# A change to a kernel

A Trainium2 kernel in raw Bass. Each change is traced through the code before it is run; then its result is given, and at the end why.

## The inputs

From the reference program:

~~~python
kernel_name = 'mk_vit_tower_d1_tok_img256_r4_731083'
~~~

The reference program's inputs, by name, type and shape:

~~~text
x: float32 [64, 1, 224, 224]
L0_tok_weight: float32 [1600, 64]
L0_tok_bias: float32 [64]
L0_attn_w_qkv: float32 [192, 64]
L0_attn_b_qkv: float32 [192]
L0_attn_w_proj: float32 [64, 64]
L0_attn_b_proj: float32 [64]
L0_attn_scale: float32 []
L0_attn_riem_scale: float32 []
L0_attn_grassman_scale: float32 []
L0_attn_bn_gamma: float32 [24]
L0_attn_bn_beta: float32 [24]
L0_attn_bn_mean: float32 [24]
L0_attn_bn_var: float32 [24]
L0_attn_conv_w: float32 [8, 24]
L0_attn_conv_b: float32 [8]
L0_ffn_router_w1: float32 [64, 32]
L0_ffn_router_b1: float32 [32]
L0_ffn_router_w2: float32 [32, 6]
L0_ffn_router_b2: float32 [6]
L0_ffn_expert_w1: float32 [6, 64, 64]
L0_ffn_expert_b1: float32 [6, 64]
L0_ffn_expert_w2: float32 [6, 64, 64]
L0_ffn_expert_b2: float32 [6, 64]
L0_ffn_expert_w3: float32 [6, 64, 64]
L0_ffn_expert_b3: float32 [6, 64]
~~~

## The kernel

This version passes the check below. Parts that the changes do not touch are left out, as marked.

~~~python
from contextlib import ExitStack
import concourse.bass as bass
from concourse import mybir
B, IMG = 64, 224
PH, PW, SH, SW = 64, 25, 64, 12
NH = (IMG - PH) // SH + 1
NW = (IMG - PW) // SW + 1
N = NH * NW
C, H = 64, 8
D = C // H
E, RH = 6, 32
EPS = 1e-5
PAIRS = B // 2
COLS = PAIRS * N
GROUPS = 4
GP = PAIRS // GROUPS
GN = GP * N
# ... lines 18 to 21 left out
QM = (QB + 1) * NI
XW = SW * (NW - 1) + PW
SP = GP // 2
SN = SP * N
STEPS = 2 * GROUPS
STRIPS = SP * NH
PER = NW + 2
RAWS, ROWS = 3, 2
XG = STRIPS * PER * SW
HS = STRIPS // 2
EN = HS * NW
# ... lines 33 to 39 stand in the diff
TT = 2 * N
T2 = PAIRS // 2
BP = PAIRS // 2
BT = T2 // 2
EW = 2 * E
ROUTE_LOGITS = 3
ROUTE_TOP = ROUTE_LOGITS + 3 + 3 * (E - 1) + 2
ROUTE_ALL = ROUTE_TOP + 9
def _columns():
    at, where = 0, {}
    for name, n in [("tok", TOK), ("vec", 32),
                    ("ident", 128), ("eye64", 64), ("center", 128), ("avg", 128), ("headmask", H), ("eye8", D * D),
                    ("wq", 128), ("wk", 128), ("wv_a", C), ("wv_b", C),
                    ("conv", 3 * HI), ("wproj", 128), ("wr1", 2 * RH), ("wr2", 2 * E), ("b3", 128), ("erow", EW),
                    ("w1", 3 * 128), ("w2", 3 * 128), ("w3", 3 * C)]:
# ... lines 55 to 62 left out
def vit_tower_kernel(nc, x, wpack, out):
# ... lines 64 to 69 left out
    with ExitStack() as ctx:
# ... lines 71 to 73 left out
        bank = [PS[:, 512 * i:512 * (i + 1)] for i in range(8)]
# ... lines 75 to 81 left out
        def tap(u, r):
            a = (0 if u % 2 == r else TOK) + (u // 2) * C
            return taps[64 * r:64 * r + 64, a:a + C]
# ... lines 85 to 92 left out
        KBD = sb("kbd", [128, PAIRS * 2 * N])
        VBD = sb("vbd", [128, PAIRS * H * 2 * (D + 1)])
        xc = sb("centered", [128, 2 * GN])
        sq = sb("square", [128, 2 * GN])
        var_eps = sb("var_eps", [TT, 2 * GROUPS * 8])
        rstd = sb("rstd", [TT, 2 * GROUPS * 8])
        minus_half = sb("minus_half", [128, 8])
        tokens_qk = sb("tokens_qk", [128, 2 * 4 * 128])
        grams_0 = sb("grams_0", [128, 8 * C + D * 32])
# ... lines 102 to 109 left out
        w3s = sb("w3_swapped", [128, 3 * C])
        b2s = sb("b2_swapped", [128, 3])
        wt = sb("weights_t", [2 * EW, 2 * GN], f32r)
        erows = sb("erows", [2 * EW, EW * C], f32r)
        kbd = KBD[:, :].rearrange("p (a k n) -> p a k n", a=PAIRS, k=2)
        vbd = VBD[:, :].rearrange("p (a h g d) -> p a h g d", a=PAIRS, h=H, g=2)
# ... lines 116 to 126 left out
        gmask = [grams_0[:, u * 4 * C:(u + 1) * 4 * C] for u in range(2)]
        cgram = grams_0[:, 8 * C:8 * C + D * 32]
# ... lines 129 to 141 left out
        osb = part(0, T2 * 2 * C)
# ... lines 143 to 152 left out
        NR = 2 * E * BT
        rt = [part(1, NR) for _ in range(7)]
        r1 = [part(1, 2 * BT) for _ in range(4)]
        outt = [part(1, GN) for _ in range(2)]
        S = {n: ctx.enter_context(nc.semaphore(n)) for n in """
            w_embed w_rest w_late pix0 pix1 pix2 pix3 pix4 pix5 pix6 pix7 taps_done sort_v sort_a raw_pads embed gelu_done prep prep_pow
            half_s xc_done sq_done cen_mm var_mm eps_s pow_s bc_mm xn_done
            zero_vbd zero_bdm pads
            q_mm k_mm q_done k_done kbd_k tok_tr v_mm qk_tok_done v_tok_done
            gram_mm gmask_done cgram_done atop_cp atop_mm g_mm aug_done elim pivots qr_pow lu linv_done sel_mm
            mstep z_mm ik_cp sel_cp z_cp bd_done kp_mm kp_done cvec_mm cvec
# ... lines 164 to 181 left out
        def to_phases(eng, copy, e, lo, hi, done):
# ... lines 183 to 185 left out
            if g >= ROWS:
                eng.wait_ge(S["embed"], g - ROWS + 1)
            src = raw(e).rearrange("p (s c u) -> p u s c", s=2, u=SW)
            copy(phases(g)[:, lo:hi, :, k, :], src[:, lo:hi]).then_inc(S[done], 1)
        def norm_parts(buf, g, tag=""):
            a = (GROUPS * (tag == "2") + g) * 8
            return buf[:, a:a + 8]
        @block.sync
        def _(sp):
            early = COL["wproj"][0]
            sp.dma_start(taps[:, 0:TOK], wpack[:, 0:TOK]).then_inc(S["w_embed"], 16)
            for e in range(STEPS):
# ... lines 198 to 201 left out
                for s in range(2):
                    b0 = s * PAIRS + e * SP
# ... lines 204 to 208 left out
                if e == 3:
                    sp.dma_start(W[:, 0:early - TOK], wpack[:, TOK:early]).then_inc(S["w_rest"], 16)
            sp.dma_start(W[:, early - TOK:], wpack[:, early:NCOLS]).then_inc(S["w_late"], 16)
            for g in range(GROUPS):
                sp.wait_ge(S["tiles_out"], g + 1)
                tiles = osb[0:TT, g * 4 * 2 * C:(g + 1) * 4 * 2 * C].rearrange("p (t h c) -> p h t c", h=2, c=C)
# ... lines 215 to 218 left out
            sp.wait_ge(S["stored"], 16 * 2 * GROUPS)
        @block.gpsimd
        def _(pool):
# ... lines 222 to 251 left out
            def keys(b):
                for g in (2 * b, 2 * b + 1):
                    pool.wait_ge(S["k_done"], g + 1)
                    pool.tensor_copy(kbd[:, g * GP:(g + 1) * GP, 0, :],
                                     k_sb[:, gcols(g)].rearrange("p (a n) -> p a n", n=N)).then_inc(S["kbd_k"], 1)
            def block_queries(s, u, wait):
                if wait:
                    pool.wait_ge(S["dots"], s - 1)
                qv = q_sb[:, ds(s * N, QB * NI)].rearrange("p (c i) -> p c i", i=NI)
                pool.tensor_tensor(qbd[u][:, :].rearrange("p (c h i) -> p c h i", c=QB, h=H),
                                   qv.unsqueeze(2).to_broadcast([128, QB, H, NI]),
                                   w("headmask").unsqueeze(1).unsqueeze(3).to_broadcast([128, QB, H, NI]),
                                   ALU.mult).then_inc(S["qbd_ready"], 1)
            def second_products():
                pool.wait_ge(S["sel_cp"], 1)
                pool.wait_ge(S["z_mm"], 1)
# ... lines 268 to 283 left out
            def second_blocks():
# ... lines 285 to 288 left out
                for g in range(2):
                    for half in range(2):
                        r = slice(64 * half, 64 * half + 64)
                        dst = bdm[r, g * GP * 128:(g + 1) * GP * 128].rearrange("p (a c) -> p a c", c=128)
                        pool.tensor_tensor(dst[:, :, 64 * half:64 * half + 64].rearrange("p a (h c) -> p a h c", c=D),
                                           z[r, g * GP:(g + 1) * GP, :].unsqueeze(2).to_broadcast([64, GP, H, D]),
                                           w("headmask")[r].unsqueeze(1).unsqueeze(3).to_broadcast([64, GP, H, D]),
                                           ALU.mult).then_inc(S["bd_done"], 1)
            inverse_std(0)
            inverse_std(1)
            first_eight(0)
            pool.wait_ge(S["atop_cp"], 2)
            keys(0)
            pool.wait_ge(S["kbd_k"], 2)
            pool.wait_ge(S["sort_v"], SHARED_STEPS)
            pool.wait_ge(S["sort_a"], ALL_SORTS)
# ... lines 305 to 319 stand in the diff
                    for k in range(2):
                        for i in range(2):
                            pool.tensor_copy(er_[:, i, :, k, :],
                                             we[:, i, :, k if i == 0 else 1 - k].unsqueeze(2).to_broadcast([2 * EW, 3, C]))\
                                .then_inc(S["erows_done"], 1)
                    pool.wait_ge(S["erows_done"], 4)
                elif s == 12:
                    second_products()
                elif s == 14:
                    second_blocks()
                    pool.wait_ge(S["bd_done"], 8)
                elif s == 25:
# ... lines 332 to 335 left out
        def steady(step, lo, hi):
            for s in range(lo, hi):
                step(s, s % 2, True)
        @block.scalar
        def _(act):
            def squares_ln(g):
# ... lines 342 to 344 left out
                nc.scalar.activation(slot(sq, g), bank[2][:, 0:GN], ACT.Square).then_inc(S["sq_done"], 1)
# ... lines 346 to 350 left out
            def center(g):
                if g >= 2:
                    act.wait_ge(S["xn_done"], g - 1)
                nc.scalar.activation(slot(xc, g), bank[2][:, 0:GN], ACT.Copy).then_inc(S["xc_done"], 1)
# ... lines 355 to 362 left out
            def gelu(g):
                act.wait_ge(S["w_rest"], 16)
                act.wait_ge(S["embed"], g + 1)
                for r in range(2):
                    src = embed_bank(g, r)[:, 0:2 * EN].rearrange("p (e a j) -> p e a j", e=2, j=NW)
                    dst = h_sb[:, gcols(g)].rearrange("p (e a i j) -> p e a i j", e=2, a=SP, i=NH)
                    nc.scalar.activation(dst[:, :, :, r, :], src[:, :, 0:SP, :], ACT.Gelu,
                                         bias=vec("tok_bias")).then_inc(S["gelu_done"], 1)
                    nc.scalar.activation(dst[:, :, 2 * r:2 * r + 2, 2, :], src[:, :, SP:HS, :], ACT.Gelu,
                                         bias=vec("tok_bias")).then_inc(S["gelu_done"], 1)
            def queries(g):
                act.wait_ge(S["q_mm"], g + 1)
                nc.scalar.activation(q_sb[:, gcols(g)], bank[4][:, 0:GN], ACT.Identity,
                                     bias=vec("bq")).then_inc(S["q_done"], 1)
            def keys(g):
                act.wait_ge(S["k_mm"], g + 1)
                nc.scalar.activation(k_sb[:, gcols(g)], bank[5][:, 0:GN], ACT.Identity,
                                     bias=vec("bk")).then_inc(S["k_done"], 1)
            def value_tokens(g):
                act.wait_ge(S["zero_vbd"], 3)
                act.wait_ge(S["v_mm"], g + 1)
# ... lines 384 to 390 stand in the diff
                if t >= 2:
                    act.wait_ge(S["gram_mm"], t - 1)
                nc.scalar.activation(qk_tok[t % 2], bank[4 + t % 2][0:64 + N, :], ACT.Copy).then_inc(S["qk_tok_done"], 1)
            def grass_keys(b):
                for g in (2 * b, 2 * b + 1):
                    act.wait_ge(S["kp_mm"], g + 1)
                    nc.scalar.activation(kbd[:, g * GP:(g + 1) * GP, 1, :],
                                         bank[KEY_BANKS[b][g % 2]][:, 0:GN].rearrange("p (a n) -> p a n", n=N),
                                         ACT.Copy).then_inc(S["kp_done"], 1)
            act.wait_ge(S["w_embed"], 16)
            nc.scalar.activation(taps[0:64, TOK:2 * TOK], taps[64:128, 0:TOK], ACT.Copy).then_inc(S["taps_done"], 1)
# ... lines 402 to 407 left out
            sort(5)
            gelu(1)
            queries(0)
            squares_ln(1)
            center(1)
            qk_tokens(0)
            qk_tokens(1)
            sort(6)
            queries(1)
            sort(7, 0)
            qk_tokens(2)
# ... lines 419 to 427 stand in the diff
            gelu(3)
            queries(2)
            keys(2)
            squares_ln(3)
# ... lines 432 to 442 stand in the diff
                act.wait_ge(S["dots"], s + 1)
                src = bank_pair(0, 128, 8 * N)
                e = er[u][:, 0:8 * N].rearrange("p (g c n) -> p g c n", g=2, n=N)
                r = er[u][:, 8 * N:24 * N].rearrange("p (g c) -> p g c", g=2)
                nc.scalar.activation(e, src.rearrange("p g (c k n) -> p g c k n", k=2, n=N)[:, :, :, 0, :],
                                     ACT.Copy).then_inc(S["sq3"], 1)
                nc.scalar.activation(r, src, ACT.Square).then_inc(S["sq3"], 1)
            def exponentials(s, u, wait):
                act.wait_ge(S["sub_s"], s + 1)
                if wait:
                    act.wait_ge(S["tr_s"], s - 1)
# ... lines 454 to 463 left out
            def heads_out(s):
                act.wait_ge(S["ot_s"], s + 1)
                if s + 1 < PAIRS:
# ... lines 467 to 469 left out
            def step(s, u, steady=False):
                if steady or 3 <= s < PAIRS + 3:
                    keys_out(s - 3, 1 - u, steady or s >= 5)
                if steady or 2 <= s < PAIRS + 2:
                    exponentials(s - 2, u, steady or s >= 4)
                if steady or s >= 5:
                    heads_out(s - 5)
                if steady or s < PAIRS:
                    squares(s, u, steady or s >= 2)
# ... lines 479 to 517 left out
                if g >= 2:
                    act.wait_ge(S["third"], 3 * (g - 1))
                lo, hi = slice(0, 64), slice(64, 128)
                a, b = h2[2 * (g % 2)], h2[2 * (g % 2) + 1]
                cols = slice(j * GN, (j + 1) * GN)
                nc.scalar.activation(a[lo, cols], bank[2][lo, 0:GN], ACT.Relu, bias=vec(f"b2_{j}")[lo]).then_inc(S["h2a_done"], 1)
                nc.scalar.activation(a[hi, cols], bank[3][hi, 0:GN], ACT.Relu, bias=vec(f"b2_{j}")[hi]).then_inc(S["h2a_done"], 1)
                if m < SHARED:
                    nc.scalar.activation(b[hi, cols], bank[2][hi, 0:GN], ACT.Relu, bias=b2s[hi, j:j + 1]).then_inc(S["h2b_act"], 1)
            def tiles_out(g):
                act.wait_ge(S["out_tr"], g + 1)
                nc.scalar.activation(osb[0:TT, g * 8 * C:(g + 1) * 8 * C], output_bank(g)[0:TT, 0:8 * C],
# ... lines 530 to 538 stand in the diff
            nc.scalar.activation(iqk, bank[6][:, 0:256], ACT.Copy).then_inc(S["sel_cp"], 1)
            steady(step, 11, 13)
            act.wait_ge(S["z_mm"], 2)
            nc.scalar.activation(zcols, bank[7][:, 0:D * BP], ACT.Copy).then_inc(S["z_cp"], 1)
            steady(step, 13, 15)
            grass_keys(1)
            steady(step, 15, 18)
            swap_halves()
            steady(step, 18, 20)
            for s in range(20, PAIRS + 5):
                step(s, s % 2)
                if s == 21:
                    squares_ln2(0)
                    squares_ln2(1)
                elif s == 26:
                    router_hidden(0)
                elif s == 27:
                    router_logits(0)
                elif s == 28:
                    router_exp(0, 0)
                elif s == 30:
                    router_exp(0, 1)
                elif s == 32:
                    weights_out(0)
                elif s == PAIRS + 2:
                    hidden_first(0)
                elif s == PAIRS + 3:
# ... lines 566 to 597 left out
        def _(dve):
# ... lines 599 to 610 left out
            def variance_eps(g, var_bank, tag=""):
                dve.wait_ge(S[f"var{tag}_mm"], g + 1)
                nc.vector.tensor_scalar(norm_parts(var_eps, g, tag), bank[var_bank][0:TT, 500:508], EPS, None,
                                        ALU.add).then_inc(S[f"eps{tag}_s"], 1)
            def scale_ln(g):
                dve.wait_ge(S["bc_mm"], g + 1)
                dve.wait_ge(S["xc_done"], g + 1)
                nc.vector.tensor_tensor(n_sb[:, gcols(g)], slot(xc, g), bank[3][:, 0:GN], ALU.mult).then_inc(S["xn_done"], 1)
# ... lines 619 to 626 left out
            def gram_blocks(t):
                dve.wait_ge(S["gram_mm"], t // 2 + 1)
                if t >= 2:
                    dve.wait_ge(S["cgram_done"], t - 1)
                if t == BT:
                    dve.wait_ge(S["g_mm"], 1)
                gm = gmask[t % 2].rearrange("p (a h d) -> p a h d", a=4, h=H)
                nc.vector.tensor_tensor(gm, bank[GRAM_BANKS[t % 2]][:, 0:4 * C].rearrange("p (a h d) -> p a h d", a=4, d=D),
                                        w("headmask").unsqueeze(1).unsqueeze(3).to_broadcast([128, 4, H, D]),
                                        ALU.mult).then_inc(S["gmask_done"], 1)
                dve.wait_ge(S["gmask_done"], t + 1)
                nc.vector.tensor_reduce(cgram.rearrange("p (d a) -> p a d", d=D)[:, 4 * (t % BT):4 * (t % BT) + 4, :],
                                        gm.rearrange("p a h d -> p a d h"), AX, ALU.add).then_inc(S["cgram_done"], 1)
# ... lines 640 to 647 left out
            def qr_load(b):
                if b == 0:
                    dve.wait_ge(S["w_rest"], 16)
# ... lines 651 to 700 left out
                                        sg.rearrange("p (h d) -> p h d", h=4).unsqueeze(3).to_broadcast([128, 4, D, D]),
                                        ALU.mult).then_inc(S["linv_done"], 1)
            def q_times_k(b):
                dve.wait_ge(S["sel_mm"], b + 1)
                J = D // 2
                link(nc.vector.tensor_copy(ik, bank[SELECT_BANK[b]][:, 128:256]), "ik_cp")
                iqv = bank[SELECT_BANK[b]][:, 0:128].rearrange("p (h j c) -> p h j c", h=4, j=J)
                ikv = ik.rearrange("p (h j c) -> p h j c", h=4, j=J)
                for j in range(J):
                    nc.vector.tensor_tensor(prods[:, j * 256:(j + 1) * 256].rearrange("p (h c a) -> p h c a", h=4, c=D),
                                            iqv[:, :, j, :].unsqueeze(3).to_broadcast([128, 4, D, D]),
# ... lines 712 to 728 stand in the diff
                        nc.vector.tensor_tensor(dst[:, :, 64 * half:64 * half + 64].rearrange("p a (h c) -> p a h c", c=D),
                                                z[r, g * GP:(g + 1) * GP, :].unsqueeze(2).to_broadcast([64, GP, H, D]),
                                                w("headmask")[r].unsqueeze(1).unsqueeze(3).to_broadcast([64, GP, H, D]),
                                                ALU.mult).then_inc(S["bd_done"], 1)
            dve.wait_ge(S["w_embed"], 16)
            nc.vector.tensor_copy(taps[64:128, TOK:2 * TOK], taps[0:64, 0:TOK]).then_inc(S["taps_done"], 1)
            for e in range(4):
                sort(e)
            dve.wait_ge(S["w_rest"], 16)
            link(nc.vector.tensor_scalar(mixc[0:HI, 0:3], vec("var_0", HI, 3), EPS, None, ALU.add), "prep")
            dve.wait_ge(S["prep_pow"], 1)
# ... lines 740 to 749 left out
            variance_eps(0, 3)
# ... lines 751 to 753 left out
            scale_ln(0)
            sort(5)
            keys(0)
            variance_eps(1, 3)
            gram_blocks(0)
            gram_blocks(1)
            scale_ln(1)
            keys(1)
            gram_blocks(2)
            gram_blocks(3)
            sort(6)
            for t in range(4, BT):
                gram_blocks(t)
            qr_load(0)
            for j in range(D - 1):
                eliminate(j)
            qr_scale(0)
            signs(0)
            for j in range(1, D):
                signs(j)
                if j == 1:
                    variance_eps(2, 3)
# ... lines 776 to 789 stand in the diff
                if wait:
                    dve.wait_ge(S["exp_s"], s - 1)
                a = bank_pair(2, 128, 4 * N).rearrange("p r (a n) -> p r a n", n=N)
                nc.vector.reduce_max(rmax[u].rearrange("p (r a) -> p r a", r=2), a, AX).then_inc(S["rmax_s"], 1)
                dve.wait_ge(S["rmax_s"], s + 1)
                nc.vector.tensor_scalar(rmaxc[u], rmax[u], cvec, None, ALU.add).then_inc(S["rmaxc_s"], 1)
                dve.wait_ge(S["rmaxc_s"], s + 1)
                nc.vector.scalar_tensor_tensor(tb[u].rearrange("p (r a n) -> p r a n", r=2, n=N), a, cvec,
                                               rmaxc[u].rearrange("p (r a) -> p r a", r=2).unsqueeze(3)
                                               .to_broadcast([128, 2, 4, N]),
                                               ALU.add, ALU.subtract).then_inc(S["sub_s"], 1)
# ... lines 801 to 813 left out
            def step(s, u, steady=False, between=None):
                if between is not None:
                    between()
                if steady or 1 <= s < PAIRS + 1:
                    row_max(s - 1, 1 - u, steady or s >= 3)
                if steady or 3 <= s < PAIRS + 3:
                    normalise(s - 3, 1 - u, steady or s >= 4)
# ... lines 821 to 836 left out
            def bc(a):
                return a[0:TT, :].unsqueeze(2).to_broadcast([TT, 2 * BT, E])
# ... lines 839 to 867 left out
            def route_weights(b):
# ... lines 869 to 874 left out
                dst = whl[0:TT, b * BT * 2 * EW:(b + 1) * BT * 2 * EW].rearrange("p (t k e) -> p t k e", k=2, e=EW)
# ... lines 876 to 893 left out
            def add_residual(g):
                dve.wait_ge(S["third"], 3 * (g + 1))
                if g >= 2:
                    dve.wait_ge(S["out_tr"], g - 1)
                nc.vector.tensor_tensor(outt[g % 2], output_bank(g)[:, 0:GN], k_sb[:, gcols(g)], ALU.add).then_inc(S["outt_done"], 1)
            def factorise(i):
                if i < D - 1:
                    eliminate(i)
                elif i == D - 1:
                    qr_scale(1)
                elif i < 2 * D:
# ... lines 905 to 916 stand in the diff
            steady(step, 14, 20)
            mid = {29: lambda: route_rank(0, 0), 30: lambda: route_rank(0, 1), 32: lambda: route_weights(0)}
            for s in range(20, PAIRS + 3):
                step(s, s % 2, False, mid.get(s))
                if s == 20:
                    residual(0)
                elif s == 21:
                    center2(0)
                    center2(1)
                elif s == 22:
                    variance_eps(0, 6, "2")
                    variance_eps(1, 7, "2")
                elif s == 24:
                    scale_ln2(0)
                    scale_ln2(1)
                elif s == 28:
# ... lines 933 to 940 left out
            variance_eps(2, 6, "2")
            variance_eps(3, 7, "2")
# ... lines 943 to 977 left out
        def _(pe):
            def embed(g, u0, u1):
                if u0 == 0:
                    pe.wait_ge(S["sort_v"], min(2 * g + 2, SHARED_STEPS))
                    if g == 0:
                        pe.wait_ge(S["taps_done"], 2)
                    elif g >= 2:
                        pe.wait_ge(S["gelu_done"], 4 * (1 if g == 2 else 3))
                    if g == GROUPS - 1:
                        pe.wait_ge(S["sort_a"], ALL_SORTS)
                for u in range(u0, u1):
                    if u == DVE_PHASES[2 * g] and g < GROUPS - 1:
                        pe.wait_ge(S["sort_a"], 2 * g + 2)
                    j = u // SW
                    for r in range(2):
                        rr = slice(64 * r, 64 * r + 64)
                        for s in range(2):
                            src = phases(g)[rr, u % SW, s].rearrange("p k (a j) -> p (k a) j", j=PER)[:, :, j:j + NW]
                            last = nc.tensor.matmul(embed_bank(g, r)[64 * s:64 * s + 64, 0:2 * EN], tap(u, r), src,
                                                    start=(u == 0), stop=(u == PW - 1))
                if u1 == PW:
                    last.then_inc(S["embed"], 1)
# ... lines 1000 to 1007 left out
            def broadcast(g, bc_bank, tag=""):
                pe.wait_ge(S[f"pow{tag}_s"], g + 1)
                for t in range(4):
                    for half in range(2):
                        r = norm_parts(rstd, g, tag)[:, 2 * t + half:2 * t + half + 1].to_broadcast([TT, C])
# ... lines 1013 to 1015 left out
            def center1(g):
                pe.wait_ge(S["gelu_done"], 4 * (g + 1))
                if g >= 1:
                    pe.wait_ge(S["xc_done"], g)
                    pe.wait_ge(S["sq_done"], g)
                if g == 2:
                    pe.wait_ge(S["aug_done"], 2)
                center(g, 2, h_sb)
            def variance1(g):
                pe.wait_ge(S["sq_done"], g + 1)
                if g >= 1:
                    pe.wait_ge(S["xn_done"], g)
                if g == 2:
                    pe.wait_ge(S["aug_done"], 3)
                variance(g, 3)
            def broadcast1(g):
                broadcast(g, 3)
            def q_and_k(g):
                pe.wait_ge(S["xn_done"], g + 1)
                if g == 0:
                    pe.wait_ge(S["cvec"], 1)
                if g >= 1:
                    pe.wait_ge(S["qk_tok_done"], 2 * g)
                nc.tensor.matmul(bank[4][:, 0:GN], w("wq"), n_sb[:, gcols(g)], start=True, stop=True).then_inc(S["q_mm"], 1)
                nc.tensor.matmul(bank[5][:, 0:GN], w("wk"), n_sb[:, gcols(g)], start=True, stop=True).then_inc(S["k_mm"], 1)
            def tokens(t):
                pe.wait_ge(S["q_done"], t // 2 + 1)
                pe.wait_ge(S["k_done"], t // 2 + 1)
                if t >= 2:
                    pe.wait_ge(S["qk_tok_done"], t - 1)
                for a in range(2):
                    for k, src in enumerate((q_sb, k_sb)):
                        for half in range(2):
                            p = 4 * t + 2 * half + a
                            last = nc.tensor.matmul(bank[4 + t % 2][64 * half:64 * half + N, (2 * a + k) * 128:(2 * a + k + 1) * 128],
                                                    src[:, p * N:(p + 1) * N], ident, start=True, stop=True)
                last.then_inc(S["tok_tr"], 1)
# ... lines 1053 to 1067 stand in the diff
                pe.wait_ge(S["qk_tok_done"], t + 1)
                if t == 0:
# ... lines 1070 to 1077 stand in the diff
                            blk = qk_tok[t % 2][64 * u:64 * u + N, a * 128 + 64 * half:a * 128 + 64 * half + 64]
                            last = nc.tensor.matmul(bank[GRAM_BANKS[u]][64 * half:64 * half + 64, a * C:(a + 1) * C], blk, blk,
                                                    start=True, stop=True)
                last.then_inc(S["gram_mm"], 1)
            def to_rows(dst, src):
                for n in range(D):
                    for r0 in range(0, 128, 32):
                        last = nc.tensor.matmul(dst[r0:r0 + 32, n * 32:(n + 1) * 32], src[:, n * 32:(n + 1) * 32],
                                                ident[:, r0:r0 + 32], start=True, stop=True)
                return last
            def first_rows(b):
                pe.wait_ge(S["atop_cp"], 2 * b + 2)
                if b == 0:
                    pe.wait_ge(S["xc_done"], 2)
                    pe.wait_ge(S["sq_done"], 2)
                else:
                    pe.wait_ge(S["gmask_done"], 2 * BT)
                to_rows(bank[2 + 4 * b], atop).then_inc(S["atop_mm"], 1)
            def gram_rows(b):
                pe.wait_ge(S["cgram_done"], (b + 1) * BT)
                pe.wait_ge(S["xn_done"], 2 * (b + 1))
                to_rows(bank[3 + 4 * b], cgram).then_inc(S["g_mm"], 1)
            def select_q_and_k(b):
                pe.wait_ge(S["linv_done"], b + 1)
                if b == 0:
                    pe.wait_ge(S["gelu_done"], 4 * GROUPS)
                else:
                    pe.wait_ge(S["v_tok_done"], 2 * GROUPS)
                li = linv.rearrange("p (h r) -> p h r", h=4)
                for k in range(2):
                    for jh in range(2):
                        last = nc.tensor.matmul(bank[SELECT_BANK[b]][64 * jh:64 * jh + 64, k * 128:(k + 1) * 128], ident[:, k:128:2],
                                                li[:, :, jh * 32:(jh + 1) * 32], start=True, stop=True)
                last.then_inc(S["sel_mm"], 1)
            def m_to_columns(b):
                pe.wait_ge(S["mstep"], (D // 2 + 2) * (b + 1))
                for c in range(D):
                    for i in range(4):
                        last = nc.tensor.matmul(bank[COLUMN_BANK[b]][32 * i:32 * i + 32, c * BP:(c + 1) * BP], mmat[:, c * 32:(c + 1) * 32],
                                                w("eye64")[:, BP * i:BP * (i + 1)], start=True, stop=True)
                last.then_inc(S["z_mm"], 1)
            def grass_keys(b):
                for g in (2 * b, 2 * b + 1):
                    pe.wait_ge(S["bd_done"], 4 * b + 2 * (g % 2) + 2)
                    if g % 2 == 1:
                        pe.wait_ge(S["bd_done"], 4 * b + 4)
                    for a in range(GP):
                        p = g * GP + a
                        i = (g % 2) * GP + a
                        for half in range(2):
                            last = nc.tensor.matmul(bank[KEY_BANKS[b][g % 2]][64 * half:64 * half + 64, a * N:(a + 1) * N],
                                                    bdm[:, i * 128 + 64 * half:i * 128 + 64 * half + 64],
                                                    k_sb[:, p * N:(p + 1) * N], start=True, stop=True)
                    last.then_inc(S["kp_mm"], 1)
# ... lines 1132 to 1142 left out
            embed(0, 0, 25)
            pe.wait_ge(S["w_rest"], 16)
            embed(1, 0, 10)
            center1(0)
            cvec()
            embed(1, 10, 15)
            variance1(0)
            embed(1, 15, 23)
            broadcast1(0)
            embed(1, 23, 25)
            q_and_k(0)
            center1(1)
            tokens(0)
            variance1(1)
            tokens(1)
            gram(0)
            broadcast1(1)
            q_and_k(1)
            gram(1)
            embed(2, 0, 3)
            tokens(2)
            tokens(3)
            embed(2, 3, 5)
            gram(2)
            embed(2, 5, 8)
            gram(3)
# ... lines 1169 to 1207 stand in the diff
            def all_dots(s, u, wait):
                pe.wait_ge(S["qbd_ready"], s + 1)
                if wait:
                    pe.wait_ge(S["sq3"], 2 * s)
                for c in range(NC4):
                    for r in range(2):
                        x = block_at(c, r)
                        for g in range(2):
                            rows = slice(64 * g, 64 * g + 64)
                            last = nc.tensor.matmul(bank[g][64 * r:64 * r + 64, c * 2 * N:(c + 1) * 2 * N],
                                                    qbd[u][rows, x * HI:(x + 1) * HI], KBD[rows, ds(s * 2 * N, 2 * N)],
# ... lines 1219 to 1258 left out
            def out_transposes(s, u, wait):
                pe.wait_ge(S["on_s"], 2 * s + 2)
                if s == PAIRS - 1:
# ... lines 1262 to 1264 left out
            def step(s, u, steady=False):
                if steady or s < PAIRS:
                    all_dots(s, u, steady or s >= 1)
                if steady or 1 <= s < PAIRS + 1:
                    mixing(s - 1, 1 - u, steady or s >= 2)
                if steady or 3 <= s < PAIRS + 3:
                    values(s - 3, 1 - u, steady or s >= 4)
                if steady or 2 <= s < PAIRS + 2:
                    transposes(s - 2, u, steady or s >= 3)
                if steady or s >= 4:
                    out_transposes(s - 4, u, steady or s >= 5)
# ... lines 1276 to 1304 left out
            def router_transposes(b):
                pe.wait_ge(S["lg_done"], 2 * b + 2)
                for t in range(BT):
# ... lines 1308 to 1343 left out
            def spread(m, half):
                g, j = divmod(m, 3)
                if m == 0 and half == 0:
                    pe.wait_ge(S["on_s"], 2 * PAIRS)
# ... lines 1348 to 1352 left out
                elif m == 6:
# ... lines 1354 to 1357 left out
                col = (E * half + 2 * j) * C
                nc.tensor.matmul(spread_bank(m, half)[:, 0:GN], erows[:, col:col + 128], slot(wt, g),
                                 start=True, stop=True).then_inc(S["spread"], 1)
            def third_layer(m):
# ... lines 1362 to 1364 left out
                        pe.wait_ge(S["tiles_out"], 1)
                    nc.tensor.matmul(output_bank(g)[:, 0:GN], w("b3", 2 * EW), slot(wt, g).bitcast(f32), start=True, stop=False)
                pe.wait_ge(S["scaled"], 2 * m + 2)
                pe.wait_ge(S["swapped"], 4)
                for half in range(2):
                    wk = w("w3") if half == 0 else w3s
                    last = nc.tensor.matmul(output_bank(g)[64 * half:64 * half + 64, 0:GN], wk[:, j * C:(j + 1) * C],
                                            h2[(2 * g + half) % 4][:, j * GN:(j + 1) * GN], start=False, stop=(j == 2))
                last.then_inc(S["third"], 1)
            def output_tiles(g):
                pe.wait_ge(S["outt_done"], g + 1)
# ... lines 1376 to 1383 stand in the diff
            steady(step, 6, 11)
            select_q_and_k(1)
            step(11, 1, True)
            step(12, 0, True)
            m_to_columns(1)
            step(13, 1, True)
            step(14, 0, True)
# ... lines 1391 to 1396 stand in the diff
            for s in range(20, PAIRS + 4):
                step(s, s % 2)
                if s in after:
                    after[s](0)
                elif s == PAIRS + 1:
                    layer1(0)
                elif s == PAIRS + 2:
                    layer2(0)
            layer1(1)
            project(1)
            spread(0, 0)
# ... lines 1408 to 1464 left out
def _pack(np, f):
# ... lines 1466 to 1469 left out
    tok = f["L0_tok_weight"].reshape(PH, PW, C)
    ta = at("tok").reshape(128, WO, C)
# ... lines 1472 to 1480 left out
    for i, n in enumerate(("bq", "bk", "bv")):
        V[:, VEC[n]] = rep(bqkv[i * C:(i + 1) * C], 2)
# ... lines 1483 to 1497 left out
    for half in range(2):
# ... lines 1499 to 1503 left out
        at("wq")[s, s] = f["L0_attn_w_qkv"][0:C].T
        at("wk")[s, s] = f["L0_attn_w_qkv"][C:2 * C].T
        at(("wv_a", "wv_b")[half])[s, :] = f["L0_attn_w_qkv"][2 * C:].T
# ... lines 1507 to 1516 left out
    for e in range(E):
# ... lines 1518 to 1520 left out
        at("w3")[r:r + 64, (e // 2) * C:(e // 2 + 1) * C] = f["L0_ffn_expert_w3"][e]
# ... lines 1522 to 1527 left out
def kernel(**inputs):
# ... lines 1529 to 1537 left out
    out = nc.dram_tensor("out_0_dram", (B, N, C), f32, kind="ExternalOutput").ap()
# ... lines 1539 to 1541 left out
~~~

## The check

Each version is built for the chip and then run in the instruction-level simulator with its race detector on. The run must end, and the outputs must be finite and agree with the reference within bounds. A version can fail by a data race, a semaphore race, a deadlock, NaN or inf, wrong values, a read of memory that it has not written, or a refusal by the build. The simulator fills memory that was never written with NaN and refuses most reads of bytes that still belong to an earlier tile. The race detector takes semaphore waits and drains, with what follows from them, as order. Queue order serves between TensorE's matmuls and transposes, except in the row-tile case below; on another engine it does not order a compute instruction's write after an earlier compute instruction's read, whatever the distance. It also counts as data races, when nothing orders them, two engines on one PSUM bank and 32-partition quadrant, reads included; two matmuls from different row tiles of one tiling mode into one bank and quadrant; and two Pool instructions in which different Q7 cores both read or both write the same 16 partitions, the cores being counted from each operand's start partition. A wait on an engine's compute instruction covers its earlier compute instructions. Most reads of SBUF or PSUM bytes last written under another tensor's name are refused, padding included.

## Change 1, to the kernel above

~~~diff
--- before.py
+++ after.py
@@ -33,7 +33,7 @@
 BG = 2 * XG
 DVE_PHASES = (8, 8, 8, 8, 8, 8, 8, 0)
 SHARED_STEPS, ALL_SORTS = 7, 7 + 3
-GRAM_BANKS = (7, 6)
+GRAM_BANKS, VALUE_BANKS = (7, 6), (2, 3, 6, 6)
 SELECT_BANK, COLUMN_BANK, KEY_BANKS = (0, 6), (1, 7), ((0, 1), (6, 7))
 WO = (PW + 1) // 2
 TOK = WO * C
@@ -305,15 +305,17 @@
             pool.memset(bdm, 0.0).then_inc(S["zero_bdm"], 1)
             pool.wait_ge(S["zero_bdm"], 1)
             inverse_std(2)
+            pool.wait_ge(S["w_rest"], 16)
+            block_queries(0, 0, False)
+            block_queries(1, 1, False)
             inverse_std(3)
             first_eight(1)
             pool.wait_ge(S["atop_cp"], 4)
             keys(1)
             pool.wait_ge(S["kbd_k"], GROUPS)
-            pool.wait_ge(S["w_rest"], 16)
             pool.wait_ge(S["w_late"], 16)
-            for s in range(PAIRS):
-                block_queries(s, s % 2, s >= 2)
+            for s in range(2, PAIRS):
+                block_queries(s, s % 2, True)
                 if s == 9:
                     er_ = erows.rearrange("p (i j k c) -> p i j k c", i=2, j=3, k=2)
                     we = w("erow", 2 * EW).rearrange("p (i j k) -> p i j k", i=2, j=3)
@@ -384,7 +386,7 @@
                 for half in range(2):
                     r = slice(64 * half, 64 * half + N)
                     nc.scalar.activation(vbd[r, g * GP:(g + 1) * GP, :, half, 0:D],
-                                         bank[6][r, :].rearrange("p (a h d) -> p a h d", a=GP, d=D),
+                                         bank[VALUE_BANKS[g]][r, :].rearrange("p (a h d) -> p a h d", a=GP, d=D),
                                          ACT.Copy).then_inc(S["v_tok_done"], 1)
             def qk_tokens(t):
                 act.wait_ge(S["tok_tr"], t + 1)
@@ -419,9 +421,7 @@
             qk_tokens(3)
             sort(7, 1)
             sort(7, 2)
-            value_tokens(0)
             gelu(2)
-            value_tokens(1)
             squares_ln(2)
             center(2)
             pivot_roots(0)
@@ -432,11 +432,11 @@
             center(3)
             qk_tokens(4)
             qk_tokens(5)
+            value_tokens(0)
+            value_tokens(1)
+            grass_keys(0)
             queries(3)
             keys(3)
-            grass_keys(0)
-            qk_tokens(6)
-            qk_tokens(7)
             def squares(s, u, wait):
                 if wait:
                     act.wait_ge(S["mix"], s - 1)
@@ -530,9 +530,12 @@
                                      ACT.Copy).then_inc(S["tiles_out"], 1)
             for s in range(6):
                 step(s, s % 2)
+                if s == 0:
+                    qk_tokens(6)
+                    qk_tokens(7)
                 if s in (3, 4):
                     value_tokens(s - 1)
-                if s == 4:
+                if s == 5:
                     pivot_roots(1)
             steady(step, 6, 11)
             act.wait_ge(S["sel_mm"], 2)
@@ -712,17 +715,19 @@
                                             ikv[:, :, j, :].unsqueeze(2).to_broadcast([128, 4, D, D]),
                                             ALU.mult).then_inc(S["mstep"], 1)
                 count["mstep"] = J
+                variance_eps(3, 3)
                 dve.wait_ge(S["mstep"], count["mstep"])
                 link(nc.vector.tensor_tensor(prods[:, 0:512], prods[:, 0:512], prods[:, 512:1024], ALU.add), "mstep")
                 link(nc.vector.tensor_tensor(mmat.rearrange("p (c h a) -> p h c a", c=D, h=4),
                                              prods[:, 0:256].rearrange("p (h c a) -> p h c a", h=4, c=D),
                                              prods[:, 256:512].rearrange("p (h c a) -> p h c a", h=4, c=D),
                                              ALU.add), "mstep")
-            def block_m(b):
-                dve.wait_ge(S["z_mm"], b + 1)
-                dve.wait_ge(S["zero_bdm"], 1)
+            def block_m(b, g):
+                if g == 0:
+                    dve.wait_ge(S["z_mm"], b + 1)
+                    dve.wait_ge(S["zero_bdm"], 1)
                 z = bank[COLUMN_BANK[b]][:, 0:D * BP].rearrange("p (c a) -> p a c", c=D)
-                for g in range(2):
+                if True:
                     for half in range(2):
                         r = slice(64 * half, 64 * half + 64)
                         dst = bdm[r, g * GP * 128:(g + 1) * GP * 128].rearrange("p (a c) -> p a c", c=128)
@@ -776,14 +781,12 @@
                 elif j == 4:
                     scale_ln(2)
             signed_inverse(0)
-            variance_eps(3, 3)
+            q_times_k(0)
             gram_blocks(8)
+            block_m(0, 0)
+            scale_ln(3)
+            block_m(0, 1)
             gram_blocks(9)
-            scale_ln(3)
-            q_times_k(0)
-            block_m(0)
-            for t in range(10, 2 * BT):
-                gram_blocks(t)
             cvec = mixc[:, 15:16]
             def row_max(s, u, wait):
                 dve.wait_ge(S["mix"], s + 1)
@@ -905,12 +908,15 @@
                     signs(i - D)
                 else:
                     signed_inverse(1)
-            at_step = {0: ((), (0,)), 1: ((), (1,)), 2: ((2,), (3,)), 3: ((4,), (5,)), 4: ((6,), (7,)), 5: ((8,), (9,)), 6: ((10,), (11,)),
-                       7: ((12,), (13,)), 8: ((14,), (15,)), 9: ((), (16,))}
+            at_step = {3: ((), (0, 1)), 4: ((2,), (3,)), 5: ((4,), (5, 6)), 6: ((7,), (8,)), 7: ((9,), (10,)), 8: ((11,), (12,)),
+                       9: ((13,), (14,)), 10: ((15,), (16,))}
             for s in range(0, 14):
                 mid, after = at_step.get(s, ((), ()))
                 step(s, s % 2, s >= 6, lambda: [factorise(i) for i in mid])
-                if s == 0:
+                if s <= 2:
+                    gram_blocks(10 + 2 * s)
+                    gram_blocks(11 + 2 * s)
+                if s == 2:
                     qr_load(1)
                 for i in after:
                     factorise(i)
@@ -1053,15 +1059,17 @@
             def values_of(g):
                 pe.wait_ge(S["xn_done"], g + 1)
                 if g == 0:
-                    pe.wait_ge(S["gmask_done"], BT)
+                    pe.wait_ge(S["xc_done"], GROUPS)
+                    pe.wait_ge(S["sq_done"], GROUPS)
+                elif g == 1:
+                    pe.wait_ge(S["xn_done"], GROUPS)
                 else:
                     pe.wait_ge(S["v_tok_done"], 2 * g)
-                if g >= 2:
                     pe.wait_ge(S["aug_done"], 5)
                 for a in range(GP):
                     c = slice((g * GP + a) * N, (g * GP + a + 1) * N)
                     for half in range(2):
-                        last = nc.tensor.matmul(bank[6][64 * half:64 * half + N, a * C:(a + 1) * C],
+                        last = nc.tensor.matmul(bank[VALUE_BANKS[g]][64 * half:64 * half + N, a * C:(a + 1) * C],
                                                 n_sb[:, c], w("wv_a" if half == 0 else "wv_b"), start=True, stop=True)
                 last.then_inc(S["v_mm"], 1)
             def gram(t):
@@ -1070,8 +1078,6 @@
                     pe.wait_ge(S["gelu_done"], 8)
                 if t > 0:
                     pe.wait_ge(S["gmask_done"], 2 * t)
-                if t == BT // 2:
-                    pe.wait_ge(S["v_tok_done"], 4)
                 for a in range(4):
                     for half in range(2):
                         for u in range(2):
@@ -1169,39 +1175,28 @@
             first_rows(0)
             embed(2, 8, 10)
             gram_rows(0)
-            embed(2, 10, 12)
-            values_of(0)
-            embed(2, 12, 25)
-            values_of(1)
-            embed(3, 0, 4)
+            embed(2, 10, 25)
+            embed(3, 0, 5)
             center1(2)
-            embed(3, 4, 8)
+            embed(3, 5, 8)
             variance1(2)
             embed(3, 8, 20)
             broadcast1(2)
             embed(3, 20, 25)
             q_and_k(2)
+            center1(3)
             tokens(4)
-            center1(3)
+            select_q_and_k(0)
+            variance1(3)
             gram(4)
             tokens(5)
-            variance1(3)
-            select_q_and_k(0)
+            m_to_columns(0)
+            values_of(0)
             broadcast1(3)
-            m_to_columns(0)
-            q_and_k(3)
+            values_of(1)
             grass_keys(0)
             gram(5)
-            tokens(6)
-            tokens(7)
-            gram(6)
-            gram(7)
-            first_rows(1)
-            gram_rows(1)
-            pe.wait_ge(S["kp_done"], 2)
-            pe.wait_ge(S["kbd_k"], GROUPS)
-            pe.wait_ge(S["v_tok_done"], 4)
-            pe.wait_ge(S["gelu_done"], 4 * GROUPS)
+            q_and_k(3)
             def block_at(c, r):
                 x = 4 * r + 2 * (c % 2) + (c // 2 if r == 0 else 1 - c // 2)
                 return min(x, QB - 1)
@@ -1376,8 +1371,19 @@
                 for t in range(4):
                     last = nc.tensor.transpose(output_bank(g)[0:TT, t * 2 * C:(t + 1) * 2 * C], outt[g % 2][:, t * TT:(t + 1) * TT], ident)
                 last.then_inc(S["out_tr"], 1)
+            pe.wait_ge(S["kp_done"], 2)
+            pe.wait_ge(S["kbd_k"], 2)
             step(0, 0)
-            for s in range(1, 6):
+            tokens(6)
+            tokens(7)
+            gram(6)
+            pe.wait_ge(S["v_tok_done"], 4)
+            step(1, 1)
+            gram(7)
+            first_rows(1)
+            gram_rows(1)
+            pe.wait_ge(S["qk_tok_done"], 8)
+            for s in range(2, 6):
                 step(s, s % 2)
                 if s in (3, 4):
                     values_of(s - 1)
@@ -1391,6 +1397,7 @@
             grass_keys(1)
             step(15, 1, True)
             pe.wait_ge(S["kp_done"], 4)
+            pe.wait_ge(S["kbd_k"], GROUPS)
             steady(step, 16, 20)
             after = {20: project, 21: center2, 22: variance2, 24: broadcast2, 26: router_hidden, 27: router_logits, 28: router_transposes,
                      32: route_weights}
~~~

### Trace

1. Hunks in order.
 - Constants: `VALUE_BANKS = (2, 3, 6, 6)`.
 - Pool: `block_queries(0)` and `(1)` move ahead of `inverse_std(3)`, touching `qbd`, `q_sb`, `headmask` and `qbd_ready`. The loop now starts at 2.
 - ACT: `value_tokens` reads `bank[VALUE_BANKS[g]]`. `value_tokens(0/1)` and `grass_keys(0)` move after `qk_tokens(5)`. `qk_tokens(6/7)` move after `step(0)`. `pivot_roots(1)` moves to s == 5.
 - DVE: `variance_eps(3, 3)` goes inside `q_times_k`. `block_m` is split by `g`. Order becomes products, `gram_blocks(8)`, `block_m(0,0)`, `scale_ln(3)`, `block_m(0,1)`, `gram_blocks(9)`. `gram_blocks(10..15)` move into steps 0 to 2, and `at_step` starts at 3.
 - PE: new waits in `values_of`; `gram` loses its `v_tok_done` wait. The prologue is reordered. `tokens(6/7)`, `gram(6/7)`, `first_rows(1)` and `gram_rows(1)` sit among steps 0 and 1. `kbd_k` is waited for at 2 and later at `GROUPS`.

2. Constants by hand: NH = 3, NW = 17, N = 51, PAIRS = 32, GP = 8, GN = 408, T2 = 16, BT = 8. One `gram(t)` increments `gram_mm` once and fills banks 7 and 6. Each `gram_blocks(t)` increments `gmask_done` and `cgram_done` once.

3. Are the early Pool query blocks fed? `block_queries(0)` and `(1)` read `q_sb` from columns 0 and 51, inside group 0 unless the slice exceeds 408 columns. `keys(0)` on Pool waits for `k_done` 2, which DVE supplies. The earlier `pool.wait_ge(S["sort_a"], ALL_SORTS)` has `sort(7, 2)` on ACT as its apparent last source, and that stands after `queries(0)` and `queries(1)`. `headmask` is covered by the moved `w_rest` wait. The allocation of `qbd` is left out, so overlap with another region cannot be judged.

4. Does `variance_eps(3, 3)` run twice, the second time against mixing in bank 3? No printed DVE call passes b = 1 to `q_times_k`. The second half goes through Pool's `second_products` and ACT's `sel_cp` copy. For b = 0 it waits for `var_mm` 4. PE issues `select_q_and_k(0)` and then `variance1(3)`, which needs `sq_done` 4 and `xn_done` 3, both available. The count fits.

5. Banks 2 and 3 for values. `values_of(0)` writes bank 2 after `xc_done` 4 and `sq_done` 4, so both ACT readers of `center1(3)`'s result are finished. `values_of(1)` writes bank 3 after `xn_done` 4, which is `scale_ln(3)`, the last reader of the broadcast. Mixing first uses the banks in `step(1, 1)`, behind `pe.wait_ge(S["v_tok_done"], 4)`. These hand-overs are ordered.

6. Banks 0 and 1. `select_q_and_k(0)` waits for `gelu_done` 16. `grass_keys(0)` writes bank 0 after `bd_done` 2 and bank 1 after `bd_done` 4, the latter covering `block_m(0,1)`, the last reader of bank 1. `step(0, 0)` overwrites both after `kp_done` 2. It reads pair 0 of `KBD`, covered by `kbd_k` 2 and `kp_done` 2. Pairs up to 15 are in groups 0 and 1, and the `GROUPS` wait stands before step 16.

7. Can the prologue cycle? DVE `gram_blocks(8)` needs `gram_mm` 5 from `gram(4)`, which PE issues before `m_to_columns(0)`. `block_m(0,0)` needs `z_mm` 1. `scale_ln(3)` needs `broadcast1(3)`, which PE reaches without `bd_done`. `block_m(0,1)` brings `bd_done` to 4 for `grass_keys(0)`. `gram_blocks(9)` brings `gmask_done` to 10, what `gram(5)` waits for. ACT reads values 0 and 1 before `grass_keys(0)`, matching PE. No cycle here.

8. Step 0. PE `tokens(6)` waits for `q_done` 4 and `k_done` 4, so banks 4 and 5 are free of `q_and_k(3)`'s readers. ACT finishes `squares(0)` and then runs `qk_tokens(6)` (`gram_mm` 5) and `qk_tokens(7)` (`gram_mm` 6, given by `gram(5)`). `gram(6)` needs `gmask_done` 12. DVE's `step(0)` has no `row_max`, and afterwards it runs `gram_blocks(10)` and `(11)`, giving 12. PE passes.

9. Step 1. PE issues `all_dots(1)` and `mixing(0)`. DVE `step(1)` calls `row_max(0)`, which waits for `mix` 1, met by `mixing(0)`. Then `gram_blocks(12)` and `(13)` run on `gram_mm` 7 and bring `gmask_done` to 14. PE's `gram(7)` waits for `2 * t` = 14 and goes through, making `gram_mm` 8.

10. Next on PE is `first_rows(1)`, whose else branch is `pe.wait_ge(S["gmask_done"], 2 * BT)`, that is 16. Who brings 14 to 16? Only `gram_blocks(14)` and `(15)`, issued on DVE by `if s <= 2:` at s = 2, after `step(2, ...)`. That step first calls `row_max(1, ...)`, whose opening line is `dve.wait_ge(S["mix"], s + 1)` with s = 1, so `mix` 2.

11. Who brings `mix` to 2? The body of `mixing` is left out, but its rate follows from its users: `squares(s)` on ACT reuses `er[u]` from two steps back on `mix >= s - 1`, and `row_max(s)` reads on `mix >= s + 1`, so it is one per mixing. `mixing(1)` is called from PE's `step(2)`, under `mixing(s - 1, ...)`. PE issues that step only after `first_rows(1)`, `gram_rows(1)` and the `qk_tok_done` 8 wait.

12. Could an earlier increment escape the circle? By that point PE has run steps 0 and 1, hence only `mixing(0)`. `between` for s = 2 is a lambda over an empty tuple, since `at_step` begins at 3. Thus DVE at `mix` 2 waits on PE, while PE at `gmask_done` 16 waits on DVE. `gram_rows(1)` needs `cgram_done` 16 as well, the same dependency. In the old order PE finished `first_rows(1)` before `step(0, 0)`, with DVE running all of `gram_blocks(10..15)` before its first `row_max`.

13. Remaining places. The later `at_step` entries cover indices 0 to 16 once each. `pivot_roots(1)` at s == 5 is beyond the stop. Neither affects the circle.

14. Ranking: the wait circle between `first_rows(1)` and `row_max(1)` holds on every schedule, because each queue is served in order and both counts are fixed at 14 and 1. The possible `qbd` overlap rests on unseen lines and cannot carry a verdict. The forecast is that PE stops in front of `first_rows(1)` and DVE in front of `row_max(1)`, so the run does not end.

Verdict before the run: it deadlocks (chance of passing: 4 in 100).

### Result

The version deadlocked.

~~~text
DeadlockException: Deadlock detected!
simulate(): machine quiescent with 57 timeline(s) still parked — deadlock:
  core 0 I-114: parked on SemWait { wait: SyncWait { sync_type: semaphore, id: 210, ant_name: Some("tiles_out"), wait_mode: sem_ge_imm, wait_value: Some(1), wait_reg: None }, receive_overhead_ns: 0 }
  core 0 I-1320: parked on SemWait { wait: SyncWait { sync_type: semaphore, id: 166, ant_name: Some("mix"), wait_mode: sem_ge_imm, wait_value: Some(2), wait_reg: None }, receive_overhead_ns: 7 }
  core 0 I-197: parked on SemWait { wait: SyncWait { sync_type: semaphore, id: 164, ant_name: Some("dots"), wait_mode: sem_ge_imm, wait_value: Some(3), wait_reg: None }, receive_overhead_ns: 35 }
[cut]
~~~

## Trying a fix

Steps 10 to 12 found it: `mix` 2 is the opening wait of `row_max(1)`, which stands ahead of `gram_blocks(14)`; `tiles_out` 1 and `dots` 3 are later consumers, and PE's line is cut. `if s <= 2:` must bring both blocks in before `step(2)`.

~~~diff
--- before.py
+++ after.py
@@ -914,7 +914,7 @@
                 mid, after = at_step.get(s, ((), ()))
                 step(s, s % 2, s >= 6, lambda: [factorise(i) for i in mid])
-                if s <= 2:
-                    gram_blocks(10 + 2 * s)
-                    gram_blocks(11 + 2 * s)
+                if s <= 1:
+                    for t in range(10 + 2 * s, 12 + 4 * s):
+                        gram_blocks(t)
                 if s == 2:
                     qr_load(1)
~~~

Blocks 10 and 11 follow step 0, blocks 12 to 15 step 1. `gmask_done` 14 releases `gram(7)`, its `gram_mm` 8 feeds blocks 14 and 15, and 16 releases `first_rows(1)` without `mix` 2. `qr_load(1)` stays after step 2, when both row products exist. The remaining risk is a race the stop hid, such as the early `qbd` writes or overlapping buffers on left-out lines; passing is more likely than not. Chance of passing: 70 in 100.

The patched version passed the check.

The run confirms that ending the circle on DVE's side lets the program finish with the check passed; the patched version was not run on a chip. The patch cures the fault. It gives up one placement: `gram_blocks(14)` and `(15)` now stand ahead of `row_max(1)`. The cause's "must" is too strong, since calling `first_rows(1)` and `gram_rows(1)` behind `mixing(1)` would also break the circle. The early query blocks had no run of their own.

## Why change 1 failed

The deciding order is in the code: a wait cannot be met by an increment that another engine has queued behind a wait on work issued only after the first wait. Before the change, PE had issued both row products ahead of `step(0, 0)`, and DVE all the gram blocks ahead of its first `row_max`. A chip would hang too. The Trainium skill's page "Debugging Trainium Hangs" names unsatisfiable semaphore waits as a cause. Not run on a chip.

The trace in hindsight. The forecast before the run was right, and by the real cause. Steps 10 to 12 decided it, and they hold. Recounted: blocks 14 and 15 need `gram_mm` 8, which `gram(7)` supplies before `first_rows(1)`, so nothing but their place behind `row_max(1)` held them back. Step 11 inferred the rate of `mix` from its users, as the body of `mixing` is left out; the parked wait for 2 agrees with it. Step 3's bound of 408 columns is loose: a slice that starts at column 51 leaves group 0 once it is longer than 357; the verdict does not turn on it. Step 3 left open whether `qbd` overlaps another region. The patched version keeps that early Pool order, so the check finds no fault in it; this says nothing of a chip.

To carry over. When setup work is interleaved into pipelined steps on two engines, write both queues side by side and check that no count one waits for is incremented only behind a wait of the other that needs work the first issues after its own wait, directly or through a third engine. Include work placed after a `step` call.
